# A change to a kernel

A Trainium2 kernel in raw Bass. Each change is traced through the code before it is run; then its result is given, and at the end why.

## The inputs

From the reference program:

~~~python
kernel_name = 'mk_prb_d1_jaxref_r4_9ba0bd'
~~~

The reference program's inputs, by name, type and shape:

~~~text
L0_attn_hidden_states: float32 [1, 2048, 512]
L0_attn_Wq: float32 [512, 384]
L0_attn_Wk: float32 [512, 384]
L0_attn_Wv: float32 [512, 768]
L0_attn_Wa: float32 [512, 6]
L0_attn_Wb: float32 [512, 6]
L0_attn_Wg: float32 [512, 768]
L0_attn_Wo: float32 [768, 512]
L0_attn_conv_wq: float32 [384, 4]
L0_attn_conv_wk: float32 [384, 4]
L0_attn_conv_wv: float32 [768, 4]
L0_attn_A_log: float32 [6]
L0_attn_dt_bias: float32 [6]
L0_attn_norm_weight: float32 [128]
L0_ffn_gate_cp: float32 [8134]
L0_ffn_up_cp: float32 [8134]
L0_ffn_down_cp: float32 [8134]
~~~

## The kernel

This version passes the check below. Parts that the changes do not touch are left out, as marked.

~~~python
import concourse.bass as bass
from concourse import mybir
from contextlib import ExitStack
import numpy as np
F32 = mybir.dt.float32
F16 = mybir.dt.float16
BF16 = mybir.dt.bfloat16
U8 = mybir.dt.uint8
ALU = mybir.AluOpType
ACT = mybir.ActivationFunctionType
T_ALL, D = 2048, 512
HB = D // 128
# ... lines 13 to 15 left out
NCH = ST // CH
NH, DK, DV = 6, 64, 128
NPAIR = NH // 2
KD, VD = NH * DK, NH * DV
TAPS = 4
NQK = 2 * KD // 128
NV = VD // 128
NBLK = NQK + NV
# ... lines 24 to 31 left out
NCOL = INTER * D // 128
NCR = NCOL // 128
MID = 64
NW = 8
# ... lines 36 to 41 left out
def spline_shapes():
# ... lines 43 to 45 left out
    first = i.reshape(NCOL, 128)[:, 0]
    knot = (i.reshape(NCOL, 128) == first[:, None]).sum(axis=1)
    step = (NCP - 1.0) / (n - 1)
    start = t.reshape(NCOL, 128)[:, 0] - first
# ... lines 50 to 53 left out
    shift = np.arange(NCOL) - first
    cuts = [0] + [int(c) for c in np.nonzero(np.diff(shift))[0] + 1] + [NCOL]
    runs = [(a, b, int(first[a])) for a, b in zip(cuts[:-1], cuts[1:])]
# ... lines 57 to 86 left out
class At:
    def __init__(self, reg, off):
        self.reg, self.off = reg, off
    def val(self, per, n):
        assert self.first() or self.off * per + n > 0
        return self.off * per + n if self.reg is None else self.reg * per + (self.off * per + n)
    def idx(self):
        return self.off if self.reg is None else self.reg + self.off
    def first(self):
        return self.reg is None and self.off == 0
# ... lines 97 to 105 left out
def bank_uses():
# ... lines 107 to 109 left out
    ring += [("blk", n) for n in range(NQK)] + gates[:2] + [("ktr", c) for c in range(NCH)]
    for n in range(NV):
        ring += [("blk", NQK + n)] + gates[2 + n:3 + n]
# ... lines 113 to 142 left out
class Preparation:
# ... lines 144 to 195 left out
    def load_small(self, sp):
# ... lines 197 to 202 left out
        sp.dma_start(P.taps[:, NQK:NBLK, :], A.cwv.rearrange("(b p) t -> p b t", p=128)).then_inc(small_in, 16)
# ... lines 204 to 243 left out
        self.nc.scalar.activation(hi, src, ACT.Copy, scale=scale).then_inc(self.hi_done, 1)
# ... lines 245 to 325 left out
def attend(nc, A, scr, P, nst=NST):
    uses, per = bank_uses()
    with ExitStack() as ctx:
# ... lines 329 to 349 left out
        og_hi = sb("og_hi", [128, NH, CH], F16)
# ... lines 351 to 373 left out
        sq = BA[:, 1, :, :].rearrange("p (n a) c -> p n (a c)", n=NQK)
# ... lines 375 to 392 left out
        ss_ready, t6_ready, rn_ready, og_ready, oghi_ready = (
            sem("ss_ready"), sem("t6_ready"), sem("rn_ready"), sem("og_ready"), sem("oghi_ready"))
# ... lines 395 to 422 left out
        def _(pe):
            def claim(u, s):
                b, n = uses[u]
                if not (s.first() and n == 0):
                    pe.wait_ge(done[b], s.val(per[b], n))
                return bank[b], full[b]
            def split_product(out, w_hi, w_lo, x_hi_, x_lo_, swap, first=True, last=True):
                todo = ((w_hi, x_hi_), (w_hi, x_lo_), (w_lo, x_hi_))
                for i, (w, xx) in enumerate(todo):
                    a, b = (xx, w) if swap else (w, xx)
                    ins = nc.tensor.matmul(out, a, b, start=first and i == 0, stop=last and i == 2)
# ... lines 434 to 457 left out
            def block_products(s, n):
                ps, f = claim(("blk", n), s)
                if n == 0:
                    for t in (NCH - 2, NCH - 1):
                        ready(pe, ("ln", t), s)
                for hb in range(HB):
                    ins = split_product(ps[:], P.w_hi[:, hb, 128 * n:128 * n + 128], P.w_lo[:, hb, 128 * n:128 * n + 128],
                                        x_hi[:, hb, :], x_lo[:, hb, :], False, hb == 0, hb == HB - 1)
                ins.then_inc(f, 1)
            def norms(ps, col, s, which):
                for n in range(NPAIR * which, NPAIR * which + NPAIR):
                    pe.wait_ge(sq_ready, s.val(NQK, n + 1))
# ... lines 470 to 488 left out
            def chunk_scores(s, c):
# ... lines 490 to 493 left out
                if c == 0:
                    pe.wait_ge(silu_done, s.val(NBLK, NQK))
# ... lines 496 to 502 left out
            def v_transposes(s, n):
                ps, f = claim(("vtr", n), s)
                pe.wait_ge(silu_done, s.val(NBLK, NQK + n + 1))
# ... lines 506 to 508 left out
            def solve(s):
                pe.wait_ge(t32_step, s.val(T32_STEPS, T32_STEPS - 1))
                for k in range(NCH + 3):
# ... lines 512 to 537 left out
                    if 0 <= c < NCH:
                        if c == 0 and not s.first():
# ... lines 540 to 561 left out
            def state_product(s, c, name, which, hf):
                ps, f = claim((name, c, hf), s)
                for h in range(hf, NH, 2):
                    rows = slice(DK * (h % 2), DK * (h % 2) + DK)
                    ins = nc.tensor.matmul(ps[:, 128 * (h // 2):128 * (h // 2) + 128], kq[rows, h // 2, which, CH * c:CH * c + CH],
                                           P.S[rows, h // 2, :], start=True, stop=True)
                ins.then_inc(f, 1)
            def recur(s, c):
                if c >= 1:
                    ready(pe, ("dS", c - 1), s)
                for hf in range(2):
                    state_product(s, c, "KS", 0, hf)
                if c >= 2:
                    project_out(s, c - 2)
                ready(pe, ("Z2", c), s)
                for hf in range(2):
                    ps, f = claim(("U", c, hf), s)
                    ready(pe, ("KS", c, hf), s)
                    for h in range(hf, NH, 2):
                        ins = nc.tensor.matmul(ps[:, 128 * (h // 2):128 * (h // 2) + 128], W[:, ch(c, h), :], Rr[:, h, :], start=True, stop=True)
                    ins.then_inc(f, 1)
                for hf in range(2):
                    state_product(s, c, "QS", 1, hf)
                if c >= 1:
                    transpose_out(s, c - 1)
                ps, f = claim(("dS", c), s)
                for hf in range(2):
                    ready(pe, ("U", c, hf), s)
                for h in range(NH):
                    r = DK * (h % 2)
                    ins = nc.tensor.matmul(ps[r:r + DK, 128 * (h // 2):128 * (h // 2) + 128], ktok[:, c, DK * h:DK * h + DK],
                                           U[:, h, :], start=True, stop=True)
                ins.then_inc(f, 1)
                pe.wait_ge(a_masked, s.val(NCH, c + 1))
                for hf in range(2):
                    ps, f = claim(("AU", c, hf), s)
                    for h in range(hf, NH, 2):
                        ins = nc.tensor.matmul(ps[:, 128 * (h // 2):128 * (h // 2) + 128], BA[:, 1, ch(c, h), :], U[:, h, :], start=True, stop=True)
                    ins.then_inc(f, 1)
            def transpose_out(s, c):
                pe.wait_ge(og_ready, s.val(NCH, c + 1))
                for hf in range(2):
                    ps, f = claim(("OT", c, hf), s)
                    for h in range(3):
                        ins = nc.tensor.transpose(ps[:, 128 * h:128 * h + 128], O[:, c % 2, 2 * h + hf, :], P.ident[:])
                    ins.then_inc(f, 1)
            def project_out(s, c):
                if c < NCH - 1:
                    ps, f = claim(("WO", c), s)
                else:
                    ps, f = bank[LATE_BANK], late_full
                for hf in range(2):
                    ready(pe, ("OT", c, hf), s)
                for h in range(NH):
# ... lines 616 to 626 stand in the diff
                if s.first():
                    pe.wait_ge(prep.lo_done, 5)
                for i in range(2):
                    gate_products(s, i // 2, i % 2)
                token_sums(s)
                for c in range(NCH):
                    chunk_scores(s, c)
                    if c < NCH // 2:
                        k_transposes(s, 2 * c)
                        k_transposes(s, 2 * c + 1)
                if s.first():
                    pe.wait_ge(prep.lo_done, 7)
                for n in range(NV):
                    block_products(s, NQK + n)
                    if n == 0:
                        query_sums(s)
                    gate_products(s, (n + 2) // 2, n % 2)
                v_transposes(s, 0)
                if before is not None:
                    ready(pe, ("KQ", NCH - 1, LATE_BANK - 4), s)
                    project_out(before, NCH - 1)
                v_transposes(s, 1)
                solve(s)
            s0 = At(None, 0)
            pe.wait_ge(prep.const_made, CONSTANTS)
            ln_transposes(s0, range(NCH))
            pe.wait_ge(prep.lo_done, 1)
            for n in range(NPAIR):
                block_products(s0, n)
            pe.wait_ge(prep.lo_done, 3)
            decay_products(s0)
            local(s0, range(NPAIR, NQK))
            pe.wait_ge(prep.lo_done, 9)
            for r in range(nst - 1):
                s, b = At(None, r + 1), At(None, r)
                for c in range(NCH):
                    recur(b, c)
                    if c == 1:
                        ln_transposes(s, range(0, NCH // 2))
                    if c == 2:
                        ln_transposes(s, range(NCH // 2, NCH))
# ... lines 668 to 679 stand in the diff
        def _(dve):
            steps = Steps(DVE_STEPS)
            t32 = Steps(T32_STEPS)
            v = nc.vector
            def ln_tile_stats(s):
                dve.wait_ge(x_in, s.val(16, 16))
                for t in range(NCH):
                    v.bn_stats(stats[:, t, :], xb[:, t, :]).then_inc(ln_step, 1)
            def ln_moments(s):
                dve.wait_ge(ln_step, s.val(LN_STEPS, NCH))
                def link_ln(ins, n):
                    ins.then_inc(ln_step, 1)
                    dve.wait_ge(ln_step, s.val(LN_STEPS, NCH + n))
                link_ln(v.tensor_tensor(mv[:, :, 0], stats[:, :, 1], stats[:, :, 4], ALU.add), 1)
                link_ln(v.tensor_tensor(ln_d[:], stats[:, :, 1], stats[:, :, 4], ALU.subtract), 2)
                link_ln(v.tensor_tensor(mv[:, :, 1], stats[:, :, 2], stats[:, :, 5], ALU.add), 3)
                link_ln(v.tensor_scalar(mv[:, :, 0], mv[:, :, 0], 0.5, None, ALU.mult), 4)
                link_ln(v.tensor_tensor(ln_d[:], ln_d[:], ln_d[:], ALU.mult), 5)
                link_ln(v.tensor_scalar(mv[:, :, 1], mv[:, :, 1], 1.0 / D, EPS, ALU.mult, ALU.add), 6)
                v.scalar_tensor_tensor(out=mv[:, :, 1], in0=ln_d[:], scalar=0.25, in1=mv[:, :, 1],
                                       op0=ALU.mult, op1=ALU.add).then_inc(ln_stats, 1)
            def ln_apply(s):
                dve.wait_ge(ln_rstd, s.val(1, 1))
                for t in range(NCH):
                    v.tensor_scalar(xb[:, t, :], xb[:, t, :], mv[:, t, 0:1], rstd[:, t:t + 1],
                                    ALU.subtract, ALU.mult).then_inc(xn_ready, 1)
            def xn_parts(s, tiles):
                for t in tiles:
                    ps, d = out_of(("ln", t))
                    dve.wait_ge(xhi_ready, s.val(NCH, t + 1))
                    cols = slice(CH * t, CH * t + CH)
                    v.tensor_tensor(x_lo[:, :, cols], ps[:].rearrange("p (b c) -> p b c", b=HB), x_hi[:, :, cols],
                                    ALU.subtract).then_inc(d, 1)
            def link(ins):
                n = steps.next()
                ins.then_inc(dve_step, 1)
                dve.wait_ge(dve_step, n)
            def decays(s):
                filled(dve, ("ab",), s)
                ps, d = out_of(("ab",))
                v.tensor_copy(ab[:].rearrange("p c n -> p (c n)"), ps[:, 0:2 * NCHH]).then_inc(d, 1)
                ready(dve, ("ab",), s)
                link(v.scalar_tensor_tensor(out=z[:], in0=ab[:, :, 0:NH], scalar=1.0 / W_SCALE,
                                            in1=P.dtb[:].unsqueeze(1).broadcast_to([128, NCH, NH]), op0=ALU.mult, op1=ALU.add))
                link(v.tensor_scalar(nb[:], ab[:, :, NH:2 * NH], -1.0 / W_SCALE, None, ALU.mult))
                v.scalar_tensor_tensor(out=az[:], in0=z[:], scalar=-1.0, in1=z[:], op0=ALU.mult, op1=ALU.max).then_inc(ab_ready, 1)
            def decays_end(s):
                dve.wait_ge(ab_exp, s.val(2, 2))
                link(v.tensor_scalar(eb[:], eb[:], 1.0, None, ALU.add))
                link(v.reciprocal(beta[:], eb[:]))
                dve.wait_ge(ab_ln, s.val(1, 1))
                link(v.scalar_tensor_tensor(out=z[:], in0=z[:], scalar=0.0, in1=ln1[:], op0=ALU.max, op1=ALU.add))
                v.tensor_tensor(g[:], z[:], P.nega[:].unsqueeze(1).broadcast_to([128, NCH, NH]), ALU.mult).then_inc(g_ready, 1)
            def convolve(s, blocks):
                for i in range(TAPS):
                    for n in blocks:
                        if i == 0:
                            dve.wait_ge(raw_ready, s.val(NBLK, n + 1))
                            if not (s.first() and n < 2):
# ... lines 739 to 854 left out
                        v.tensor_scalar(W[TOP, NH * c:NH * c + NH, BOTTOM], heads64(ps, TOP), -1.0, None,
                                        ALU.mult).then_inc(d, 1)
            def right_sides(s, c):
                for hf in range(2):
                    u = ("KS", c, hf)
                    filled(dve, u, s)
                    ps, d = out_of(u)
                    for h in range(hf, NH, 2):
                        ins = v.scalar_tensor_tensor(out=Rr[:, h, :], in0=ps[:, 128 * (h // 2):128 * (h // 2) + 128],
                                                     scalar=ngam[:, ch(c, h):ch(c, h) + 1], in1=V[:, c, h, :],
                                                     op0=ALU.mult, op1=ALU.add)
                    ins.then_inc(d, 1)
            def state(s, c):
                u = ("dS", c)
                filled(dve, u, s)
                ps, d = out_of(u)
                for b in range(NPAIR):
                    ins = v.scalar_tensor_tensor(out=P.S[:, b, :], in0=P.S[:, b, :], scalar=gC[:, c, b:b + 1],
                                                 in1=ps[:, 128 * b:128 * b + 128], op0=ALU.mult, op1=ALU.add)
                ins.then_inc(d, 1)
            def outputs(s, c):
                for hf in range(2):
                    ready(dve, ("QS", c, hf), s)
                    u = ("AU", c, hf)
                    filled(dve, u, s)
                    ps, d = out_of(u)
                    o = O[:, c % 2, hf:NH:2, :]
                    v.tensor_tensor(o, heads3(ps), o, ALU.add).then_inc(d, 1)
            def mean_squares(s, c):
                dve.wait_ge(ss_ready, s.val(NCH, c + 1))
                v.scalar_tensor_tensor(out=t6[:, c % 2, :], in0=ss[:, c % 2, :], scalar=1.0 / (DV * W_SCALE ** 2),
                                       in1=eq[:, NH * c:NH * c + NH], op0=ALU.mult, op1=ALU.add).then_inc(t6_ready, 1)
            def gated(s, c):
                dve.wait_ge(rn_ready, s.val(NCH, c + 1))
                for h in range(NH):
                    o = O[:, c % 2, h, :]
                    ins = v.scalar_tensor_tensor(out=o, in0=o, scalar=rn[:, c % 2, h:h + 1],
                                                 in1=gate[:, c, DV * h:DV * h + DV], op0=ALU.mult, op1=ALU.mult)
                ins.then_inc(og_ready, 1)
            def og_part(s, c):
                for hf in range(2):
                    dve.wait_ge(oghi_ready, s.val(2 * NCH, 2 * c + hf + 1))
                    ps, d = out_of(("OT", c, hf))
                    hs = slice(hf, NH, 2)
                    v.tensor_tensor(og_lo[:, hs, :], heads3(ps), og_hi[:, hs, :], ALU.subtract).then_inc(d, 1)
            def residual(s, c):
                if c < NCH - 1:
                    filled(dve, ("WO", c), s)
                    ps, d = out_of(("WO", c))
                else:
                    dve.wait_ge(late_full, s.val(1, 1))
                    ps, d = bank[LATE_BANK], late_done
                dve.wait_ge(xr_in[c % 2], s.val(16 * NCH // 2, 16 * (c // 2 + 1)))
                v.scalar_tensor_tensor(out=xr[:, c % 2, :], in0=ps[:], scalar=W_SCALE ** -2, in1=xr[:, c % 2, :],
                                       op0=ALU.mult, op1=ALU.add).then_inc(d, 1)
# ... lines 910 to 915 stand in the diff
                    if s.first() and c < NSTG - 1:
                        prep.piece_low(dve, NSTG + 1 + c)
                    if c < NCH // 2:
                        k_tokens(s, 2 * c)
                        k_tokens(s, 2 * c + 1)
                if s.first():
                    prep.spline_coefficients(dve)
                query_scales(s)
                invert_blocks(s)
                if before is not None:
                    residual(before, NCH - 1)
                solve(s)
            def recur(b, c, following=None):
                right_sides(b, c)
                if following is not None and c == 0:
                    ln_tile_stats(following)
                if c >= 1:
                    mean_squares(b, c - 1)
                if following is not None and c == 1:
                    ln_apply(following)
                if c >= 2:
                    residual(b, c - 2)
                if c >= 1:
                    gated(b, c - 1)
                state(b, c)
                if following is not None and c == 0:
                    ln_moments(following)
                if c >= 1:
                    og_part(b, c - 1)
                outputs(b, c)
            def outputs_end(b):
                mean_squares(b, NCH - 1)
                gated(b, NCH - 1)
                residual(b, NCH - 2)
                og_part(b, NCH - 1)
            s0 = At(None, 0)
            steps.start(s0)
            ln_tile_stats(s0)
            ln_moments(s0)
            ln_apply(s0)
            prep.piece_low(dve, 0)
            xn_parts(s0, range(NCH))
            prep.piece_low(dve, 1)
            prep.decay_weights_low(dve)
            prep.piece_low(dve, 2)
            prep.piece_low(dve, 3)
            dve.wait_ge(prep.small_in, prep.SMALL)
            dve.wait_ge(prep.nega_ready, 2)
            dve.wait_ge(prep.const_made, CONSTANTS)
            convolve(s0, (0, 1))
            decays(s0)
            convolve(s0, (2, 3))
            decays_end(s0)
            convolve(s0, (4, 5))
            prep.piece_low(dve, NSTG)
            local(s0, NQK)
            for r in range(nst - 1):
                s, b = At(None, r + 1), At(None, r)
                steps.start(s)
                recur(b, 0, s)
                recur(b, 1, s)
                xn_parts(s, range(0, NCH // 2))
                recur(b, 2)
# ... lines 979 to 985 stand in the diff
            b = At(None, nst - 1)
            for c in range(NCH):
                recur(b, c)
            outputs_end(b)
            residual(b, NCH - 1)
        @block.scalar
        def _(act):
            sc = nc.scalar
            def xn_high(s, tiles):
                if not s.first() and tiles[0] == 0:
                    act.wait_ge(spilled, s.val(32, 0))
                for t in tiles:
                    filled(act, ("ln", t), s)
                    ps, _ = out_of(("ln", t))
                    sc.activation(x_hi[:, :, CH * t:CH * t + CH], ps[:].rearrange("p (b c) -> p b c", b=HB),
                                  ACT.Copy).then_inc(xhi_ready, 1)
            def decays(s):
                act.wait_ge(ab_ready, s.val(1, 1))
                sc.activation(e1[:], az[:], ACT.Exp, scale=-1.0).then_inc(ab_exp, 1)
                sc.activation(eb[:], nb[:], ACT.Exp).then_inc(ab_exp, 1)
                act.wait_ge(ab_exp, s.val(2, 1))
                sc.activation(ln1[:], e1[:], ACT.Ln, bias=P.ones[:, 0:1]).then_inc(ab_ln, 1)
            def gates(s, c, h):
                if not s.first():
                    act.wait_ge(og_ready, s.val(NCH, 0))
                u = ("gate", c, h)
                filled(act, u, s)
                ps, d = out_of(u)
                sc.activation(gate[:, c, 384 * h:384 * h + 384], ps[:, 0:384], ACT.Silu, scale=1.0 / W_SCALE).then_inc(d, 1)
            def raw_out(s, n):
                u = ("blk", n)
                filled(act, u, s)
                ps, d = out_of(u)
                if not (s.first() and n < 3):
                    act.wait_ge(raw_ready, s.val(NBLK, n - 2))
                    if 3 <= n < NQK + 3:
                        act.wait_ge(cv_ready, s.val(NQK, n - 2))
                    else:
                        act.wait_ge(v_conv, s.val(NV, (n - 2 if n < 3 else n - NQK - 2)))
                sc.activation(raw[:, n % 3, TAPS - 1:], ps[:], ACT.Copy, scale=1.0 / W_SCALE).then_inc(d, 1)
            def v_taps(s, n):
                i = n - NQK
                act.wait_ge(raw_ready, s.val(NBLK, n + 1))
                act.wait_ge(silu_done, s.val(NBLK, n - 1))
                if i >= 2:
                    act.wait_ge(v_conv, s.val(NV, i - 1))
                else:
                    filled(act, ("D", NCH - 1, 1), s)
                    ready(act, ("KQ", NCH - 1, len(KQ_HEADS) - 1), s)
                    if i == 1:
                        filled(act, ("qsums",), s)
                for t in range(TAPS):
                    dst = cv[:, n % 2, :] if t == 0 else tap_products[i % 2][:, t - 1, :]
                    ins = sc.activation(dst, raw[:, n % 3, t:t + ST], ACT.Copy, scale=P.taps[:, n, t:t + 1])
                ins.then_inc(taps_ready, 1)
            def v_tokens(s, n):
                u = ("vtr", n)
                filled(act, u, s)
                ps, d = out_of(u)
                if n == 0:
                    act.wait_ge(nk_ready, s.val(1, 1))
                for c in range(NCH):
                    ins = sc.activation(V[:, c, n, :], ps[:, 128 * c:128 * c + 128], ACT.Copy, scale=nk[:, ch(c, n):ch(c, n) + 1])
                ins.then_inc(d, 1)
            def silu(s, n):
                if n < NQK:
                    act.wait_ge(cv_ready, s.val(NQK, n + 1))
                    dst = kq[:, n % NPAIR, n // NPAIR, :]
                else:
                    act.wait_ge(v_conv, s.val(NV, n - NQK + 1))
                    dst = vT[:, n % 3, :]
                    if n - NQK >= 3:
                        filled(act, ("vtr", n - NQK - 3), s)
                sc.activation(dst, cv[:, n % 2, :], ACT.Silu).then_inc(silu_done, 1)
            def decay_exps(s):
                ready(act, ("sums",), s)
                tot = sums[:, 2 * NCHH:3 * NCHH].rearrange("p (c b r) -> p c b r", c=NCH, r=2)
                sc.activation(gam[:], sums[:, 0:NCHH], ACT.Exp).then_inc(dec_ready, 1)
                sc.activation(suf[:], sums[:, NCHH:2 * NCHH], ACT.Exp).then_inc(dec_ready, 1)
                for r in range(2):
                    rows = slice(DK * r, DK * r + DK)
                    sc.activation(gC[rows, :, :], tot[rows, :, :, r], ACT.Exp).then_inc(dec_ready, 1)
            def pair_exps(s, c):
                if c:
                    ready(act, ("KQ", c - 1, len(KQ_HEADS) - 1), s)
                for hf in range(2):
                    u = ("D", c, hf)
                    filled(act, u, s)
                    ps, d = out_of(u)
                    sc.activation(E[:, hf:NH:2, :], ps[:, 0:HALF].rearrange("p (h c) -> p h c", h=3), ACT.Exp).then_inc(d, 1)
            def take_diagonals(s, c):
                if s.first() and c == 0:
                    act.wait_ge(prep.diag_cleared, 1)
                ready(act, ("KQ", c, len(KQ_HEADS) - 1), s)
                for q in range(NSUB):
                    rows = slice(SUB * q, SUB * q + SUB)
                    ins = sc.activation(diag[rows, NH * c:NH * c + NH, :], BA[rows, 0, NH * c:NH * c + NH, rows], ACT.Copy)
                ins.then_inc(diag_ready, 1)
            def place_inverses(s):
                act.wait_ge(t32_step, s.val(T32_STEPS, T32_STEPS - 1))
# ... lines 1086 to 1096 stand in the diff
                        silu(s, n - 2)
                    if n == 3 and s.first():
                        decays(s)
                gates(s, 0, 0)
                gates(s, 0, 1)
                silu(s, NQK - 2)
                silu(s, NQK - 1)
                decay_exps(s)
                for c in range(NCH):
                    pair_exps(s, c)
                    if c:
                        take_diagonals(s, c - 1)
                    if s.first() and c < NSTG - 1:
                        prep.piece_high(act, NSTG + 1 + c)
                take_diagonals(s, NCH - 1)
                for n in range(NV):
                    raw_out(s, NQK + n)
                    if n == NV - 1:
                        silu(s, NQK + n - 2)
                    v_taps(s, NQK + n)
                    gates(s, (n + 2) // 2, n % 2)
                    if n in (1, 2, 3, NV - 1):
                        silu(s, NQK + n - 1)
                v_tokens(s, 0)
                v_tokens(s, 1)
                silu(s, NBLK - 1)
                place_inverses(s)
                for c in range(NCH):
                    v_tokens(s, c + 2)
                    u = ("X2", c)
                    filled(act, u, s)
                    ps, d = out_of(u)
                    sc.activation(X2s[BOTTOM, c % 2, :, :], ps[BOTTOM, 0:64 * NH].rearrange("p (h c) -> p h c", h=NH),
                                  ACT.Copy).then_inc(d, 1)
            def q_state(s, c):
                for hf in range(2):
                    u = ("QS", c, hf)
                    filled(act, u, s)
                    ps, d = out_of(u)
                    for h in range(hf, NH, 2):
                        ins = sc.activation(O[:, c % 2, h, :], ps[:, 128 * (h // 2):128 * (h // 2) + 128], ACT.Copy,
                                            scale=gam[:, ch(c, h):ch(c, h) + 1])
                    ins.then_inc(d, 1)
            def updates(s, c):
                for hf in range(2):
                    u = ("U", c, hf)
                    filled(act, u, s)
                    ps, d = out_of(u)
                    sc.activation(U[:, hf:NH:2, :], ps[:, 0:HALF].rearrange("p (h d) -> p h d", h=3), ACT.Copy).then_inc(d, 1)
            def squares(s, c):
                if c:
                    act.wait_ge(ss_ready, s.val(NCH, c))
                for h in range(NH):
                    if h < 2:
                        ready(act, ("AU", c, h), s)
                    ins = sc.activation(junk[:, h, :], O[:, c % 2, h, :], ACT.Square, accum_out=ss[:, c % 2, h:h + 1])
                ins.then_inc(ss_ready, 1)
            def og_high(s, c):
                for hf in range(2):
                    u = ("OT", c, hf)
                    filled(act, u, s)
                    ps, _ = out_of(u)
                    sc.activation(og_hi[:, hf:NH:2, :], ps[:, 0:HALF].rearrange("p (h c) -> p h c", h=3),
                                  ACT.Copy).then_inc(oghi_ready, 1)
            def recur(b, c):
                updates(b, c)
                q_state(b, c)
                if c >= 1:
                    og_high(b, c - 1)
                squares(b, c)
            def outputs_end(b):
                og_high(b, NCH - 1)
                act.wait_ge(ss_ready, b.val(NCH, NCH))
            s0 = At(None, 0)
            for i in range(NSTG):
                prep.load_piece(act, i)
            prep.piece_high(act, 0)
            act.wait_ge(prep.const_made, CONSTANTS)
            xn_high(s0, range(NCH))
            prep.piece_high(act, 1)
            prep.decay_weights_high(act)
            prep.piece_high(act, 2)
            prep.piece_high(act, 3)
            prep.decay_rates(act)
            local(s0)
            for r in range(nst - 1):
                s, b = At(None, r + 1), At(None, r)
                for c in range(NCH):
                    recur(b, c)
                    if c == 1:
# ... lines 1187 to 1194 stand in the diff
            outputs_end(b)
        @block.gpsimd
        def _(pool):
            g_ = nc.gpsimd
            def ln_scale(s):
                pool.wait_ge(ln_stats, s.val(1, 1))
                g_.tensor_tensor(out=rstd[:], in0=mv[:, :, 1], in1=P.mhalf[:, 0:NCH], op=ALU.pow).then_inc(ln_rstd, 1)
            def spill(s):
                for t in (NCH - 2, NCH - 1):
                    ready(pool, ("ln", t), s)
                pool.dma_start(scr.xh[s.idx()], x_hi[:].rearrange("p b c -> p (b c)")).then_inc(spilled, 16)
                pool.dma_start(scr.xl[s.idx()], x_lo[:].rearrange("p b c -> p (b c)")).then_inc(spilled, 16)
            def norm_scale(s, c):
                pool.wait_ge(t6_ready, s.val(NCH, c + 1))
                g_.tensor_tensor(out=rn[:, c % 2, :], in0=t6[:, c % 2, :], in1=P.mhalf[:, 0:NH], op=ALU.pow).then_inc(rn_ready, 1)
            def halo(s, n):
                ready(pool, ("blk", n), s)
                g_.tensor_tensor(out=raw[:, n % 3, 0:TAPS - 1], in0=P.halo[:, n, :], in1=P.zeros[:], op=ALU.add).then_inc(halo_used, 1)
                pool.wait_ge(halo_used, s.val(NBLK, n + 1))
                g_.tensor_tensor(out=P.halo[:, n, :], in0=raw[:, n % 3, ST:ST + TAPS - 1], in1=P.zeros[:], op=ALU.add).then_inc(raw_ready, 1)
            def add_taps(s, n):
                i = n - NQK
                tp, c = tap_products[i % 2], cv[:, n % 2, :]
                pool.wait_ge(taps_ready, s.val(NV, i + 1))
                g_.tensor_tensor(out=c, in0=c, in1=tp[:, 0, :], op=ALU.add).then_inc(tap_step, 1)
                g_.tensor_tensor(out=tp[:, 1, :], in0=tp[:, 1, :], in1=tp[:, 2, :], op=ALU.add).then_inc(tap_step, 1)
                pool.wait_ge(tap_step, s.val(2 * NV, 2 * i + 2))
                g_.tensor_tensor(out=c, in0=c, in1=tp[:, 1, :], op=ALU.add).then_inc(v_conv, 1)
            def square(s, n):
                pool.wait_ge(silu_done, s.val(NBLK, n + 1))
                src = kq[:, n % NPAIR, n // NPAIR, :]
                g_.tensor_tensor(out=square_of(n), in0=src, in1=src, op=ALU.mult).then_inc(sq_ready, 1)
            def masked_g(s, c):
                if c:
                    filled(pool, ("D", c - 1, 1), s)
                g_.tensor_tensor(out=gm[:], in0=P.upto[:].unsqueeze(1).broadcast_to([128, NH, CH]),
                                 in1=g[:, c, :].unsqueeze(2).broadcast_to([128, NH, CH]), op=ALU.mult).then_inc(gm_ready, 1)
            def mask_weights(s, c):
                ready(pool, ("KQ", c, len(KQ_HEADS) - 1), s)
                a = BA[:, 1, NH * c:NH * c + NH, :]
                g_.tensor_tensor(out=a, in0=a, in1=P.upto[:].unsqueeze(1).broadcast_to([128, NH, CH]),
                                 op=ALU.mult).then_inc(a_masked, 1)
            def local(s):
                for n in range(NQK):
                    halo(s, n)
                    if n == 4:
                        pool.wait_ge(g_ready, s.val(1, 1))
                        masked_g(s, 0)
                    if n >= 2:
                        square(s, n - 2)
                square(s, NQK - 2)
                ready(pool, ("sums",), s)
                g_.tensor_tensor(out=nk[:], in0=sums[:, 3 * NCHH:4 * NCHH], in1=P.phalf[:, 0:NCHH],
                                 op=ALU.pow).then_inc(nk_ready, 1)
                masked_g(s, 1)
                square(s, NQK - 1)
                for c in range(1, NCH):
                    if c + 1 < NCH:
                        masked_g(s, c + 1)
                    mask_weights(s, c - 1)
                for n in range(NQK, NBLK + 1):
                    if s.first() and n == NBLK - 2:
                        pool.wait_ge(prep.coef_out, prep.COEF_OUT)
                        g_.memset(W[:], 0.0).then_inc(prep.cleared, 1)
                    if n < NBLK:
                        halo(s, n)
                    if n > NQK:
                        add_taps(s, n - 1)
                mask_weights(s, NCH - 1)
                if s.first():
                    pool.wait_ge(prep.cleared, 1)
                pool.wait_ge(a_masked, s.val(NCH, NCH))
                pool.wait_ge(t32_step, s.val(T32_STEPS, T32_STEPS))
                for n, q in enumerate((2, 3, 0, 1)):
                    rows = slice(SUB * q, SUB * q + SUB)
                    g_.tensor_copy(W[rows, :, rows], Wc[rows, 0:NCHH, :]).then_inc(w_placed, 1)
                    pool.wait_ge(w_placed, s.val(NSUB, n + 1))
# ... lines 1272 to 1276 left out
            local(s0)
            for r in range(nst - 1):
# ... lines 1279 to 1285 left out
                local(s)
# ... lines 1287 to 1290 left out
        def _(sp):
            def load_x(s, b):
                if b is not None:
                    sp.wait_ge(v_conv, b.val(NV, NV))
                sp.dma_start(xb[:], x_v[s.idx()]).then_inc(x_in, 16)
            def load_residual(s, c):
                if not (s.first() and c < 2):
# ... lines 1298 to 1334 left out
DVE_STEPS = 3 * NQK + 5 + 2
LN_STEPS = NCH + 6
T32_STEPS = 5 + 2 * (SUB - 1) + 2 * (SUB // 2 - 1)
def feed(nc, A, scr, nst=NST):
    with ExitStack() as ctx:
# ... lines 1340 to 1344 left out
        NG = IB * HB
# ... lines 1346 to 1373 left out
        before = part(NG * NW // 4).bitcast(U8).rearrange("p (c e) -> p c e", e=NW)
# ... lines 1375 to 1426 left out
        def _(sp):
# ... lines 1428 to 1434 left out
            def load_x(s):
                if not s.first():
# ... lines 1437 to 1463 left out
        def _(pool):
            g_ = nc.gpsimd
            def load_y(s, t):
                if not (s.first() and t < 2):
# ... lines 1468 to 1505 left out
        def _(pe):
# ... lines 1507 to 1514 left out
            def features(s, k):
                if not (s.first() and k < 2):
                    pe.wait_ge(feat_ready, s.val(NP, k - 1))
                if s.first() and k % 2 == 0:
# ... lines 1519 to 1535 left out
            def gate_up(s, i, m):
                ps, made, read = ((pg[i % 2], gate_made, sg_ready), (pu[i % 2], up_made, h_ready))[m]
                if not (s.first() and i < 2):
                    pe.wait_ge(read, s.val(IB, i - 1))
                if s.first() and i % 8 == 0 and m == 0:
# ... lines 1541 to 1546 left out
            def down(s, t):
                if not (s.first() and t < 2):
# ... lines 1549 to 1557 left out
            def groups(s, following):
                if following is not None:
                    pe.wait_ge(x_in, following.val(32, 32))
                for k in range(NP):
# ... lines 1562 to 1564 left out
                    if following is not None:
# ... lines 1566 to 1595 left out
        def _(act):
# ... lines 1597 to 1613 left out
            def feature_hi(s, k):
                act.wait_ge(feat_made, s.val(NP, k + 1))
                if not s.first():
# ... lines 1617 to 1626 left out
            def gated(s, i):
                act.wait_ge(gate_made, s.val(IB, i + 1))
                if not (s.first() and i < 2):
                    act.wait_ge(h_ready, s.val(IB, i - 1))
                sc.activation(sg[:, i % 2, :], pg[i % 2][:], ACT.Silu, scale=1.0 / W_SCALE).then_inc(sg_ready, 1)
# ... lines 1632 to 1634 left out
            def groups(s, following):
                for k in range(NP):
                    for i in (2 * k, 2 * k + 1):
                        gated(s, i)
                        if i >= 1:
                            inter_hi(s, i - 1)
                    if following is not None and k >= 1:
                        feature_hi(following, k - 1)
                inter_hi(s, IB - 1)
                if following is not None:
# ... lines 1645 to 1670 left out
        def _(dve):
# ... lines 1672 to 1693 left out
            def sample_masks():
                dve.wait_ge(tables_in, 32)
                wide = gknot.unsqueeze(2).broadcast_to([128, NG, NW])
                link(v.tensor_tensor(before, wide, sample, ALU.is_gt))
# ... lines 1698 to 1701 left out
            def first_samples(m):
                dve.wait_ge(early_step, (1 + HORNER, EARLY_STEPS)[m])
                link(v.copy_predicated(cf[:, m, :, 8:NF], before, early[:, m]))
# ... lines 1705 to 1712 left out
            def product(s, i):
                dve.wait_ge(sg_ready, s.val(IB, i + 1))
                dve.wait_ge(up_made, s.val(IB, i + 1))
                if not (s.first() and i < 2):
# ... lines 1717 to 1726 left out
            def groups(s, following):
                for k in range(NP):
# ... lines 1729 to 1732 left out
                    if following is not None and k >= 1:
                        feature_lo(following, k - 1)
                inter_lo(s, IB - 1)
                if following is not None:
# ... lines 1737 to 1802 left out
        self.ident, self.ones, self.after, self.upto = (sb(n, [128, 128]) for n in ("ident", "ones", "after", "upto"))
        self.pair = sb("pair", [128, 2])
        self.mhalf, self.phalf = sb("mhalf", [128, NCH * NH]), sb("phalf", [128, NCH * NH])
        self.S, self.halo, self.zeros = (
            sb("S", [128, NPAIR, DV]), sb("halo", [128, NBLK, TAPS - 1]), sb("zeros", [128, TAPS - 1]))
# ... lines 1808 to 1834 left out
~~~

## The check

Each version is built for the chip and then run in the instruction-level simulator with its race detector on. The run must end, and the outputs must be finite and agree with the reference within bounds. A version can fail by a data race, a semaphore race, a deadlock, NaN or inf, wrong values, a read of memory that it has not written, or a refusal by the build. The simulator fills memory that was never written with NaN and refuses most reads of bytes that still belong to an earlier tile.

## Change 1, to the kernel above

~~~diff
--- before.py
+++ after.py
@@ -616,11 +616,6 @@
                     ins = split_product(ps[:], P.wo_hi[:, h, :], P.wo_lo[:, h, :], og_hi[:, h, :], og_lo[:, h, :], True,
                                         h == 0, h == NH - 1)
                 ins.then_inc(f, 1)
-            def outputs_end(s, between):
-                project_out(s, NCH - 2)
-                between(0)
-                transpose_out(s, NCH - 1)
-                between(1)
             def local(s, blocks, before=None):
                 for n in blocks:
                     block_products(s, n)
@@ -668,12 +663,18 @@
                 for t in (NCH - 2, NCH - 1):
                     ready(pe, ("ln", t), s)
                 decay_products(s)
-                outputs_end(b, lambda n: block_products(s, n))
-                local(s, range(2, NQK), b)
+                block_products(s, 0)
+                block_products(s, 1)
+                block_products(s, 2)
+                block_products(s, 3)
+                project_out(b, NCH - 2)
+                transpose_out(b, NCH - 1)
+                local(s, range(4, NQK), b)
             b = At(None, nst - 1)
             for c in range(NCH):
                 recur(b, c)
-            outputs_end(b, lambda n: None)
+            project_out(b, NCH - 2)
+            transpose_out(b, NCH - 1)
             ready(pe, ("WO", NCH - 2), b)
             project_out(b, NCH - 1)
         @block.vector
@@ -910,6 +911,9 @@
             def local(s, first, before=None):
                 for n in range(first, NQK, 2):
                     convolve(s, (n, n + 1))
+                    if n == 2 and before is not None:
+                        residual(before, NCH - 2)
+                        og_part(before, NCH - 1)
                 token_scales(s)
                 for c in range(NCH):
                     scores(s, c)
@@ -979,7 +983,8 @@
                 xn_parts(s, range(NCH // 2, NCH))
                 recur(b, 3)
                 decays(s)
-                outputs_end(b)
+                mean_squares(b, NCH - 1)
+                gated(b, NCH - 1)
                 convolve(s, (0, 1))
                 decays_end(s)
                 local(s, 2, b)
@@ -1086,11 +1091,13 @@
                 for q in range(2):
                     rows = slice(SUB * q, SUB * q + SUB)
                     sc.activation(T1[rows, :, rows], Tc[rows, 0:NCHH, :], ACT.Copy).then_inc(t_placed, 1)
-            def local(s):
+            def local(s, before=None):
                 for n in range(NQK):
                     raw_out(s, n)
-                    if n == 1 and not s.first():
+                    if n == 1 and before is not None:
                         decays(s)
+                    if n == 3 and before is not None:
+                        outputs_end(before)
                     if n == 1 and s.first():
                         prep.piece_high(act, NSTG)
                     if n >= 2:
@@ -1187,8 +1194,7 @@
                         xn_high(s, range(0, NCH // 2))
                     if c == 2:
                         xn_high(s, range(NCH // 2, NCH))
-                outputs_end(b)
-                local(s)
+                local(s, b)
             b = At(None, nst - 1)
             for c in range(NCH):
                 recur(b, c)
~~~

### Trace

1. Hunks in order.
   - PE: `outputs_end` with its callback is removed.
   - PE main loop: was WO(2), blk0, OT(3), blk1, blk2...; now blk0 to blk3, `project_out(b, NCH - 2)`, `transpose_out(b, NCH - 1)`, then blk4 on. The tail after the loop keeps its order.
   - DVE `local`: `residual(before, NCH - 2)` and `og_part(before, NCH - 1)` come after `convolve(s, (2, 3))`.
   - DVE loop: only `mean_squares` and `gated` stay ahead of `convolve(s, (0, 1))`.
   - ACT `local`: takes `before`; `outputs_end(before)` follows `raw_out(s, 3)`. The `decays` guard is reworded.
   - ACT loop: `outputs_end(b)` is replaced by `local(s, b)`.
   - Memory and counters touched: the banks of blk, WO and OT; `O`, `og_hi`, `og_lo`, `xr`, `raw`, `cv`, `kq`; `og_ready`, `oghi_ready`, `ss_ready`, `silu_done`.

2. Sizes. NQK = 2*384/128 = 6, NV = 6, NBLK = 12, NPAIR = 3. The residual indices and the even/odd `xr` slots fit NCH = 4. PE still issues blk0 to blk5 exactly once: 0 to 3 explicitly and 4, 5 from `range(4, NQK)`. For s0, `local(s0, range(NPAIR, NQK))` with `range(NPAIR)` earlier is untouched. Each OT, WO, residual and og_part is also issued once per step, so totals per semaphore are unchanged.

3. Guards. On DVE, s0 calls `local(s0, NQK)`, so its convolve loop is empty and `before` is None. Later steps call `local(s, 2, b)`, where n == 2 occurs once. On ACT, s0 has `before=None`, so `decays` uses the n == 3 branch; later steps use n == 1. The names exist: ACT and DVE each retain their own `outputs_end`, and PE has no remaining caller of the removed one.

4. Does ACT stall before giving DVE what it needs? For r = 0 (s = 1) ACT issues raw_out 0, raw_out 1, decays, raw_out 2, silu 0, raw_out 3, outputs_end(b), silu 1.
   - raw_out 3 waits `raw_ready` for value 1 of this step (Pool halo 0) and `cv_ready` for value 1 (DVE convolve of block 0).
   - DVE reaches `convolve(s, (0, 1))` after `gated(b, 3)`. That waits `rn_ready`, fed from t6, fed from ss_ready by squares(b, 3), which ACT issued in recur. None of it needs OT(3), so raw_out 3 proceeds.

5. `outputs_end(b)` on ACT waits for OT(b, 3, hf) to be filled. PE gets there after blk3 and WO(2). WO(2) waits ready OT(b, 2, hf), given by `og_part(b, 2)` in DVE `recur(b, 3)`. OT(3) waits `og_ready` at b.val(4, 4), given by `gated(b, 3)`, now ahead of the convolutions. Both are satisfied without later ACT work.

6. `convolve(s, (2, 3))` precedes residual(2) on DVE. Its cv slots are n % 2, so block 3 reuses slot 1, which silu 1 reads. The guard under `if not (s.first() and n < 2)` is left out; a wait for silu 1 is expected. Silu 1 stands behind ACT `outputs_end(b)`, hence behind OT(3). Does OT(3) need residual(2)? By data it does not: transposes read `O[:, 1]`, and residual touches WO's bank and `xr`. Only a bank shared by WO(2) and OT(3) would close a cycle PE, DVE, ACT. The deciding bank map is left out; nothing printed shows such sharing.

7. Can blk1, blk2 or blk3 claim a bank whose last use in b is WO(2) or OT(3)? `claim` waits `s.val(per, n)`, which includes all uses of b, so that would hang. The ring assignment is partly left out. What shows is that ln tiles of s are claimed after recur(b, 1) and recur(b, 2), so their banks cannot hold recur(b, 3) or OT(3) uses even in the passing order. The projection blocks appear in the ring list; if they rotate over banks the ln tiles also take, they are free of it. Between blocks, done comes from raw_out: blk3 could at most wait for raw_out 0 to 2, which ACT issues before its outputs_end. No cycle shows.

8. `og_hi` and `og_lo` overwrite. PE issues WO(2), reading both for chunk 2, then OT(3). `og_high(b, 3)` waits filled OT, and `og_part` waits `oghi_ready`. The Trainium skill's TensorE page states that matmuls start and complete in program order, so OT's increment covers WO's reads. WO(3) comes after v_transposes(0) and waits ready OT(3, hf) from og_part. Closed.

9. Early writes of the new step. Silu 0 writes `kq`, and Pool square 0 writes into the `sq` view of `BA[:, 1]`, while AU(b, 3) reads BA and KS/QS read kq. Formerly ACT's OT wait preceded them. Now the chain is blk0 filled, raw_out 0, halo, convolve, silu 0, square 0. blk0 was issued on PE after all of recur(b, 3), so the same in-order completion rule covers AU(3) and QS(3).

10. The `ss_ready` wait inside ACT `outputs_end` now follows raw_out 0 to 3 and silu 0. It still precedes squares(s, 0), which writes `junk` and `ss[:, 0]` without its own `ss_ready` wait. convolve follows `gated`, which transitively waits for all four ss increments. raw_out 0 to 2 and decays write `raw`, `e1`, `eb`, `ln1`; no printed line aliases those with `junk`. The allocations in 351-373 are left out.

11. `O[:, 1]` is read by OT(3) while DVE convolves. convolve and silu target cv and kq; under its own name O is next written by q_state of the new step, after its filled waits on PE work later than OT. `gate` is read by `gated(b, 3)`, and ACT `gates` still waits `og_ready` at s.val(NCH, 0). `xr` slot 0 is read and written by residual(2), guarded by `xr_in`; the store and reload on SP hang on its done count, now only later.

12. Counters. Neither `residual` nor `og_part` calls `link`, so DVE_STEPS and the order of `steps.next()` stay. Pool's masked_g(0) waits `g_ready` from `decays_end`, issued before convolve(2, 3), so that wait is not held by the moved work; square 1 waits for silu 1, which comes once OT(3) fills. PE needs no square until the norms after blk5. WO(3) waits ready KQ in LATE_BANK, far later, and DVE takes residual(3) after invert_blocks as before.

13. Weighing. The moves on the three engines are consistent: gated stays early, raw_out 3 precedes ACT's stall, and og data is ordered through OT. The riskiest new arrangement is ACT waiting for OT(3) ahead of silu 1 while DVE holds residual(2) behind convolve(2, 3). It is closed on the data side by `pe.wait_ge(og_ready, ...)` needing only `gated(b, 3)`. The remaining risk is a hidden bank shared by WO and OT or blocks (deadlock), then a hidden alias (race). The forecast is a pass.

Verdict before the run: it passes the check (chance of passing: 71 in 100).

### Result

The version passed the check.

## Why change 1 passed

A near version failed with a data race:

~~~text
RaceCondition: Single-core race (core 0)
READ(og_hi) without proper synchronization with prior op WRITE(og_hi) which is Activation instruction #206, but this READ is only synchronized with Activation instructions through #205.
Prior Instruction I-6654 : ACT Activation wait:S[full5]>=16 out=[dt.float16@og_hi_set:[[768, 128], [256, 3], [1, 128]]] in=[dt.float32@bank4_set+512:[[1024, 128], [1, 384]], 0, 1, 0] func=ActivationFunctionType.Copy  update:S[oghi_ready]++1
[cut]
~~~

From that version to this one:

~~~diff
--- before.py
+++ after.py
@@ -666,8 +666,8 @@
                 block_products(s, 0)
                 block_products(s, 1)
-                transpose_out(b, NCH - 1)
                 block_products(s, 2)
                 block_products(s, 3)
                 project_out(b, NCH - 2)
+                transpose_out(b, NCH - 1)
                 local(s, range(4, NQK), b)
             b = At(None, nst - 1)
@@ -914,4 +914,5 @@
                     if n == 2 and before is not None:
                         residual(before, NCH - 2)
+                        og_part(before, NCH - 1)
                 token_scales(s)
                 for c in range(NCH):
@@ -986,5 +987,4 @@
                 gated(b, NCH - 1)
                 convolve(s, (0, 1))
-                og_part(b, NCH - 1)
                 decays_end(s)
                 local(s, 2, b)
@@ -1096,6 +1096,7 @@
                     raw_out(s, n)
                     if n == 1 and before is not None:
+                        decays(s)
+                    if n == 3 and before is not None:
                         outputs_end(before)
-                        decays(s)
                     if n == 1 and s.first():
                         prep.piece_high(act, NSTG)
~~~

The place most easily broken is the single `og_hi` buffer, which serves chunk 2 and then chunk 3. `project_out(b, NCH - 2)` reads it on PE. `og_high(b, NCH - 1)` on ACT overwrites it, and its only printed protection is `filled(act, u, s)` on `("OT", c, hf)`. That wait covers the reads only if PE issues the projection before the transpose. This version does: `project_out(b, NCH - 2)` and then `transpose_out(b, NCH - 1)`. The Trainium skill's TensorE page says matmuls start and complete in program order, so OT's `ins.then_inc(f, 1)` implies that the earlier reads are over.

The near version issued `transpose_out(b, NCH - 1)` after block 1, ahead of blocks 2 and 3 and `project_out(b, NCH - 2)`. ACT could then write chunk 3's high part while the projection of chunk 2 had still to read. The message names that pair's write: an ACT Copy into `og_hi`, fed from bank4, updating `oghi_ready`, with the reader synchronized one ACT instruction short. The reader is likely the moved projection; the message does not print it. The deciding rule is in the code: one buffer, released only through PE order.

The split product also reads `og_lo`, and `og_part` overwrites it only after `oghi_ready`, so the same order covers it.

The trace in hindsight. The forecast was right. Step 8 decided it: WO(2) before OT(3) on PE, with `filled` on OT before `og_high`. Step 10 is right in "raw_out 0 to 3 and silu 0": the `if n >= 2` and `if n == 3` tests stand in one loop body, and `outputs_end(before)` precedes `silu(s, n - 2)`, so at n = 3 the order is raw_out 0 to 3 with silu 0 from n = 2; that count holds on recount. Step 6 rested on the left-out convolve guard and bank map, step 7 on the left-out ring, and step 10 on left-out allocations. The pass settles these doubts for the simulator: no deadlock through a shared bank and no race through an alias. It settles nothing for the chip.

To carry over. When matmuls and transposes are reordered on PE around a single-buffered operand, check that the wait which releases the buffer's next writer leads back, directly or through another engine's wait, to an increment on the matmul or transpose that makes the last read of the old contents, or on a matmul, transpose or explicit drain issued after it on PE.
